# A change to a kernel

A Trainium2 kernel in raw Bass. Each change is traced through the code before it is run; then its result is given, and at the end why.

## The inputs

From the reference program:

~~~python
kernel_name = 'mk_decoder_postln_d2_seqx_r4_f7ab2e'
~~~

The reference program's inputs, by name, type and shape:

~~~text
x: float32 [8, 256, 512]
ctx_2048: float32 [8, 256, 512]
L0_attn_Wq: float32 [512, 512]
L0_attn_Wk: float32 [512, 512]
L0_attn_Wv: float32 [512, 512]
L0_attn_Wo: float32 [512, 512]
L0_xattn_ssm_kernel: float32 [32, 512]
L0_xattn_D: float32 [32]
L0_ffn_weight: float32 [512, 512]
L0_ffn_norm_weight: float32 [512]
L1_attn_Wqkv: float32 [8192, 512]
L1_attn_Wz: float32 [4096, 512]
L1_attn_Wb: float32 [32, 512]
L1_attn_Wa: float32 [32, 512]
L1_attn_conv_w: float32 [8192, 4]
L1_attn_dt_bias: float32 [32]
L1_attn_A_log: float32 [32]
L1_attn_norm_w: float32 [128]
L1_attn_Wout: float32 [512, 4096]
L1_xattn_decay: float32 [1, 16, 1]
L1_ffn_W1: float32 [2048, 512]
L1_ffn_W2: float32 [512, 2048]
~~~

## The kernel

This version passes the check below. Parts that the changes do not touch are left out, as marked.

~~~python
import numpy as np
from contextlib import ExitStack
import concourse.bass as bass
from concourse import mybir
F32 = mybir.dt.float32
F16 = mybir.dt.float16
BF16 = mybir.dt.bfloat16
ALU = mybir.AluOpType
ACT = mybir.ActivationFunctionType
AX = mybir.AxisListType
ENG = mybir.EngineType
P = 128
B, S, D = 8, 256, 512
TOK = B * S
NT = TOK // P
KC = D // P
class Signal:
    def __init__(self, sem, per=0, step=1):
        self.sem, self.per, self.step = sem, per, step
    def at(self, k, unit=0):
        return unit * (self.per * self.step) + k * self.step
# ... lines 22 to 26 left out
class Parts:
# ... lines 28 to 34 left out
    def sb(self, name, shape, dt=F32):
        return self.ctx.enter_context(self.nc.sbuf_tensor(f"{self.stage}_{name}", shape, dt))
    def banks(self):
        return [self.ctx.enter_context(self.nc.psum_tensor(f"{self.stage}_bank{i}", [P, 512], F32))
# ... lines 39 to 46 left out
        self.loaded = {name: pt.counter(name + "_loaded", 0, 16) for name, _, _, _ in loads}
# ... lines 48 to 72 left out
def norm_stage(nc, X, name, guarded=False, square=None, product=None):
    with ExitStack() as ctx:
        pt = Parts(nc, name, ctx)
        sb = pt.sb
        st, mv = sb("st", [P, NT, 6]), sb("mv", [P, NT, 2])
        var, rs, t = sb("var", [P, NT]), sb("rs", [P, NT]), sb("t", [P, NT])
        nb = sb("nb", [P, NT])
        M, iM, ov = sb("M", [P, NT]), sb("iM", [P, NT]), sb("ov", [P, NT])
        mxs, gd, sca = pt.counter("max"), pt.counter("guard"), pt.counter("scaled")
        shift, sact, moved = pt.counter("shift"), pt.counter("scaled_act"), pt.counter("moments_act")
        by_act = NT if product else BY_ACT
        turned, multiplied = pt.counter("turned"), pt.counter("multiplied")
        if product:
            (ahead, ident), bank = product, pt.banks()
            R = ahead.to["R"]
        SA = STATS_BY_ACT
        junk, sm = sb("junk", [P, SA, D]), sb("sums", [P, 3, SA])
# ... lines 90 to 93 left out
        def _(dve):
# ... lines 95 to 141 left out
            if square is not None:
                ve.tensor_tensor(t[:, :], rs[:, :], rs[:, :], ALU.mult).then_inc(newton.sem, 1)
                dve.wait_ge(newton.sem, newton.at(4))
                ve.tensor_tensor(square[:, :], t[:, :], mv[:, :, 1], ALU.mult).then_inc(newton.sem, 1)
            ve.scalar_tensor_tensor(nb[:, :], mv[:, :, 0], -1.0, rs[:, :], ALU.mult, ALU.mult)\
                .then_inc(shift.sem, 1)
# ... lines 148 to 155 left out
        if product:
            @block.tensor
            def _(pe):
                pe.wait_ge(ahead.loaded["R"].sem, ahead.loaded["R"].at(1))
# ... lines 160 to 167 left out
        def _(act):
            nc.scalar.preload_act_table_set("natural_log_exp_and_others")
            if guarded:
                act.wait_ge(gd.sem, gd.at(2))
                for i in range(SA):
                    nc.scalar.activation(X[:, i, :], X[:, i, :], ACT.Copy, scale=iM[:, i:i + 1]).then_inc(sact.sem, 1)
# ... lines 174 to 179 left out
            nc.scalar.activation(sm[:, 1, :], sm[:, 0, :], ACT.Copy, scale=-1.0 / D).then_inc(squares.sem, 1)
            act.wait_ge(squares.sem, squares.at(1))
            for i in range(SA):
                nc.scalar.activation(junk[:, i, :], X[:, i, :], ACT.Square, bias=sm[:, 1, i:i + 1],
                                     accum_out=sm[:, 2, i:i + 1]).then_inc(squares.sem, 1)
            act.wait_ge(ve_.sem, ve_.at(1))
            nc.scalar.activation(t[:, :], var[:, :], ACT.Ln).then_inc(tab.sem, 1)
            act.wait_ge(tab.sem, tab.at(1))
            nc.scalar.activation(rs[:, :], t[:, :], ACT.Exp, scale=-0.5).then_inc(tab.sem, 1)
            act.wait_ge(shift.sem, shift.at(1))
            for i in range(by_act):
                nc.scalar.activation(X[:, i, :], X[:, i, :], ACT.Identity, bias=nb[:, i:i + 1],
                                     scale=rs[:, i:i + 1]).then_inc(out.sem, 1)
# ... lines 193 to 197 left out
def attn_uses():
    ahead = ["q0", "k0", "v0", "v1", "q1", "k1", "q2", "k2", "q3", "k3"]
# ... lines 200 to 208 left out
def attn_stage(nc, X, consts, ahead, x_dram, xT, WqT, WkT, WvT, WoT, ctxT, dec, decayed):
    with ExitStack() as ctx:
        pt = Parts(nc, "attn", ctx)
        sb, counter = pt.sb, pt.counter
# ... lines 213 to 217 left out
        SC = float(HD) ** -0.5
        W = {n: sb("w" + n, [P, KC, D]) for n in "qkv"}
        W["o"] = W["q"]
        Wh, Wl = ({n: sb(f"w{n}{part}", [P, KC, D], F16) for n in "qkvo"} for part in "hl")
        xt = sb("xt", [P, 2, KC, S])
# ... lines 223 to 225 left out
        ib, mneg = sb("ib", [P, P], BF16), sb("mneg", [P, 3, P], BF16)
        mx, nm = sb("mx", [P, 2, 2, 4]), sb("nm", [P, 2, 2, 4])
        rs, ri = sb("rs", [P, 2, 2, 4]), sb("ri", [P, 2, 4])
# ... lines 229 to 240 left out
        st, mv = sb("st", [P, NT, 6]), sb("mv", [P, NT, 2])
        var, rn, tn, nb = (sb(n, [P, NT]) for n in ("var", "rn", "tn", "nb"))
# ... lines 243 to 249 left out
        wo, add = counter("wout"), counter("added")
# ... lines 251 to 261 left out
        def _(sp):
            sp.dma_start(xt[:, 0, :, :], xT[:, :, 0:S]).then_inc(load[0].sem, 16)
            for n, src in zip("qkv", (WqT, WkT, WvT)):
                sp.dma_start(W[n][:, :, :], src).then_inc(wl[n].sem, 16)
            sp.dma_start(xt[:, 1, :, :], xT[:, :, S:2 * S]).then_inc(load[1].sem, 16)
# ... lines 267 to 270 left out
            def x_load(n):
                sp.wait_ge(xls.sem, xls.at(n - 1))
                sp.dma_start(xt[:, n % 2, :, :], xT[:, :, n * S:(n + 1) * S]).then_inc(load[n % 2].sem, 16)
# ... lines 274 to 295 left out
        def _(pool):
            gp = nc.gpsimd
            gp.memset(mneg[:, :, :], 0.0).then_inc(cst.sem, 1)
            gp.tensor_copy(ib[:, :], ident[:, :]).then_inc(cst.sem, 1)
# ... lines 300 to 420 left out
        def _(act):
            se = nc.scalar
            se.preload_act_table_set("natural_log_exp_and_others")
            def weight_high(n):
                act.wait_ge(wl[n].sem, wl[n].at(1))
                se.activation(flat(Wh[n][:, :, :]), flat(W[n][:, :, :]), ACT.Copy, scale=WS).then_inc(wh[n].sem, 1)
            def x_high(n):
# ... lines 428 to 430 left out
                se.activation(flat(x16[:, n % 2, :, :]), flat(xt[:, n % 2, :, :]), ACT.Copy).then_inc(xhs.sem, 1)
            def take(i):
# ... lines 433 to 443 left out
                se.activation(dst, src, ACT.Copy, scale=1.0 / WS).then_inc(pc.sem, 1)
            def exps(j):
# ... lines 446 to 448 left out
                for r in range(4):
                    se.activation(pr[:, j % 2, r, P:3 * P], sc4[:, r, P:3 * P], ACT.Exp, bias=nm[:, j % 2, 1, r:r + 1],
                                  scale=SC, accum_out=rs[:, j % 2, 1, r:r + 1])
                    last = se.activation(pr[:, j % 2, r, 0:P], sc4[:, r, 0:P], ACT.Exp,
                                         bias=nm[:, j % 2, 0, r:r + 1], scale=SC,
                                         accum_out=rs[:, j % 2, 0, r:r + 1])
                last.then_inc(ex.sem, 1)
            def acopy(j):
                act.wait_ge(av.sem, av.at(j + 1))
                se.activation(ah[:, j % KC, :], vb[:, 0:S], ACT.Copy).then_inc(ahs.sem, 1)
            def ctx_square(p):
                act.wait_ge(cload[p % 2].sem, cload[p % 2].at(p // 2 + 1))
                se.activation(ctx2[:, p % 2, :], ctx2[:, p % 2, :], ACT.Square).then_inc(csq.sem, 1)
# ... lines 462 to 467 left out
            def norm_root(n):
                t = slice(2 * n, 2 * n + 2)
                act.wait_ge(vars_.sem, vars_.at(n + 1))
                se.activation(tn[:, t], var[:, t], ACT.Ln).then_inc(ln.sem, 1)
                act.wait_ge(ln.sem, ln.at(n + 1))
                se.activation(rn[:, t], tn[:, t], ACT.Exp, scale=-0.5).then_inc(root.sem, 1)
# ... lines 474 to 508 left out
        def _(dve):
            ve = nc.vector
            def reciprocals(j):
# ... lines 512 to 514 left out
                ve.reciprocal(ri[:, :, :], rs[:, j % 2, :, :]).then_inc(rec.sem, 1)
            def maxima(j):
                dve.wait_ge(sc.sem, sc.at(j + 1))
                ve.tensor_reduce(mx[:, j % 2, 1, :], sc4[:, :, P:3 * P], AX.X, ALU.max).then_inc(mxs.sem, 1)
                ve.tensor_reduce(mx[:, j % 2, 0, :], sc4[:, :, 0:P], AX.X, ALU.max).then_inc(mxs.sem, 1)
                dve.wait_ge(mxs.sem, mxs.at(2 * j + 2))
                ve.tensor_scalar(nm[:, j % 2, :, :], mx[:, j % 2, :, :], -SC, None, ALU.mult).then_inc(nms.sem, 1)
# ... lines 522 to 530 left out
            def x_low(n):
                dve.wait_ge(xhs.sem, xhs.at(n + 1))
                ve.tensor_tensor(flat(xlow[:, n % 2, :, :]), flat(xt[:, n % 2, :, :]), flat(x16[:, n % 2, :, :]),
                                 ALU.subtract).then_inc(xls.sem, 1)
            def alow(j):
                dve.wait_ge(ahs.sem, ahs.at(j + 1))
                ve.tensor_tensor(al[:, j % KC, :], vb[:, 0:S], ah[:, j % KC, :], ALU.subtract).then_inc(als.sem, 1)
# ... lines 538 to 557 left out
            def norm_stats(n):
                for i in (2 * n, 2 * n + 1):
                    dve.wait_ge(add.sem, add.at(i + 1))
                    ve.bn_stats(st[:, i, :], X[:, i, :]).then_inc(stats.sem, 1)
                for i in (2 * n, 2 * n + 1):
                    dve.wait_ge(stats.sem, stats.at(i + 1))
                    ve.bn_aggr(mv[:, i, :], st[:, i, :]).then_inc(mom.sem, 1)
                dve.wait_ge(mom.sem, mom.at(2 * n + 2))
                t = slice(2 * n, 2 * n + 2)
                ve.tensor_scalar(var[:, t], mv[:, t, 1], 1e-5, None, ALU.add).then_inc(vars_.sem, 1)
# ... lines 568 to 610 left out
CH, HR = 32, 8
HW = 12
# ... lines 613 to 616 left out
def conv_stage(nc, X, consts, ahead, kpad, dskip, kp_dram, chunks, ternary, wscales):
    with ExitStack() as ctx:
        pt = Parts(nc, "conv", ctx)
        sb, counter = pt.sb, pt.counter
        bank = pt.banks()
        ident = consts["ident"]
        C = ahead.to["C"]
# ... lines 624 to 635 left out
        kadd, xt, xc = counter("kadd"), counter("xt"), counter("xc")
# ... lines 637 to 639 left out
        wf = sb("wf", [P, 3, D])
        wt = spare[:, 0:D].bitcast(BF16).rearrange("p (a d) -> p a d", a=2)
# ... lines 642 to 662 left out
        def toeplitz(h):
            return bass.AP(kp_dram.tensor, h * PADK, [[1, P], [1, D]])
# ... lines 665 to 700 left out
        def _(pool):
# ... lines 702 to 709 left out
            pool.wait_ge(ahead.loaded["C"].sem, ahead.loaded["C"].at(1))
            pool.wait_ge(zero.sem, zero.at(1))
            pool.wait_ge(xc.sem, xc.at(KC * 4))
# ... lines 713 to 742 left out
        def _(pe):
            te = nc.tensor
            for j in range(KC * 4):
                kc, tg = j // 4, j % 4
                if j >= 4:
                    pe.wait_ge(xc.sem, xc.at(j - 3))
# ... lines 749 to 751 left out
                last.then_inc(xt.sem, 1)
# ... lines 753 to 777 left out
        def _(act):
            for j in range(KC * 4):
                kc, tg = j // 4, j % 4
                act.wait_ge(xt.sem, xt.at(j + 1))
                dst = xT[:, kc, :].rearrange("p (t r) -> p t r", r=HW)[:, tg * 64:(tg + 1) * 64, :]
                src = bank[j % 4][:, :].rearrange("p (t r) -> p t r", r=HR)
                nc.scalar.activation(dst[:, :, 0:HR], src, ACT.Copy)
                nc.scalar.activation(dst[:, :, HR:HW], src[:, :, 0:HW - HR], ACT.Copy).then_inc(xc.sem, 1)
            act.sem_inc(g["yc"].sem, 2 * g["yc"].per)
            def weight_sum(c):
# ... lines 788 to 792 left out
                nc.scalar.activation(wt[:, c % 2, :], wf[:, c % 3, :], ACT.Abs, accum_out=wpart[:, c:c + 1])\
                    .then_inc(wused.sem, 1)
            def weight_totals():
                act.wait_ge(wused.sem, wused.at(NC_))
                for m in range(3):
                    if m:
                        act.wait_ge(wsum.sem, wsum.at(m))
                    nc.scalar.activation(wt[:, 0, 0:len(of[m])], wpart[:, of[m][0]:of[m][-1] + 1], ACT.Identity,
                                         accum_out=wtot[:, 0, m:m + 1]).then_inc(wsum.sem, 1)
            def weight_ternary(c):
# ... lines 803 to 808 left out
                nc.scalar.activation(wf[:, n % 3, :], wf[:, n % 3, :], ACT.Identity, bias=magic[:, 0:1],
                                     scale=wscale[:, 1, m:m + 1]).then_inc(wround.sem, 1)
# ... lines 811 to 813 left out
                nc.scalar.activation(wt[:, c % 2, :], wf[:, n % 3, :], ACT.Sign, bias=magic[:, 1:2])\
                    .then_inc(wused.sem, 1)
            for h in range(CH):
                act.wait_ge(g["mm"].sem, g["mm"].at(1, h + 2))
                act.wait_ge(g["pp"].sem, g["pp"].at(3, h))
                nc.scalar.activation(ys[:, h % 2, :], bank[4 * (h % 2)][:, 0:PAIRS], ACT.Copy)\
# ... lines 820 to 827 left out
        def _(dve):
            ve = nc.vector
            dve.wait_ge(xc.sem, xc.at(KC * 4))
# ... lines 831 to 862 left out
            for m in range(3):
                size = len(of[m]) * P * D
# ... lines 865 to 875 left out
def ffn0_stage(nc, X, consts, ahead, normw, square):
    with ExitStack() as ctx:
        pt = Parts(nc, "ffn0", ctx)
        sb, counter = pt.sb, pt.counter
        bank = pt.banks()
        ident = consts["ident"]
        wq, wscale = ahead.to["W"], ahead.to["scale"]
        gam = sb("gam", [P, D])
        xn = sb("xn", [P, NT, D])
        v, t, r = (sb(n, [P, NT]) for n in ("v", "t", "r"))
        mx = sb("mx", [P, NT])
        sc = sb("sc", [P, 8])
        xq = sb("xq", [P, 4, D], BF16)
        xqT = sb("xqT", [P, 4, KC, P], BF16)
        ib = sb("ib", [P, P], BF16)
        ld = counter("load", 0, 16)
        names = ("v", "tab", "nt", "xn", "xg", "mx", "gm", "sc", "q1", "q2", "tr", "tc", "mm", "add", "ib")
# ... lines 893 to 898 left out
        def _(pool):
            gp = nc.gpsimd
            gp.tensor_copy(ib[:, :], ident[:, :]).then_inc(g["ib"].sem, 1)
            pool.wait_ge(g["mx"].sem, g["mx"].at(NT + 1))
            gp.partition_all_reduce(sc[:, 1:2], sc[:, 0:1], P, bass.bass_isa.ReduceOp.max).then_inc(g["gm"].sem, 1)
        @block.scalar
        def _(act):
            s_ = nc.scalar
            s_.preload_act_table_set("natural_log_exp_and_others")
            act.wait_ge(g["v"].sem, g["v"].at(1))
            s_.activation(t[:, :], v[:, :], ACT.Ln).then_inc(g["tab"].sem, 1)
            act.wait_ge(g["tab"].sem, g["tab"].at(1))
            s_.activation(r[:, :], t[:, :], ACT.Exp, scale=-0.5).then_inc(g["tab"].sem, 1)
            for i in range(NT):
# ... lines 913 to 915 left out
                s_.activation(xqT[:, i % 4, :, :].rearrange("p a b -> p (a b)"),
                              bank[i % 2][:, 0:256].bitcast(BF16), ACT.Copy).then_inc(g["tc"].sem, 1)
        @block.vector
        def _(dve):
# ... lines 920 to 932 left out
            for i in range(NT):
                dve.wait_ge(g["xn"].sem, g["xn"].at(i + 1))
                ve.tensor_reduce(mx[:, i:i + 1], xn[:, i, :], AX.X, ALU.max, apply_absolute_value=True)\
                    .then_inc(g["mx"].sem, 1)
            dve.wait_ge(g["mx"].sem, g["mx"].at(NT))
            ve.tensor_reduce(sc[:, 0:1], mx[:, :], AX.X, ALU.max).then_inc(g["mx"].sem, 1)
# ... lines 939 to 943 left out
            dve.wait_ge(ahead.loaded["scale"].sem, ahead.loaded["scale"].at(1))
# ... lines 945 to 948 left out
            def quantise(i):
# ... lines 950 to 954 left out
                ve.tensor_scalar(xq[:, i % 4, :], xn[:, i, :], MAGIC, 127.0, ALU.subtract, ALU.min).then_inc(g["q2"].sem, 1)
# ... lines 956 to 962 left out
                                            ALU.add).then_inc(g["add"].sem, 1)
        @block.tensor
        def _(pe):
            te = nc.tensor
            pe.wait_ge(g["ib"].sem, g["ib"].at(1))
            for i in range(NT + 1):
                if i < NT:
# ... lines 970 to 972 left out
                    for kc in range(KC):
                        last = te.transpose(bank[i % 2][:, kc * 64:(kc + 1) * 64].bitcast(BF16),
                                            xq[:, i % 4, kc * P:(kc + 1) * P], ib[:, :])
                    last.then_inc(g["tr"].sem, 1)
                j = i - 1
                if j >= 0:
                    pe.wait_ge(g["tc"].sem, g["tc"].at(j + 1))
                    pe.wait_ge(ahead.loaded["W"].sem, ahead.loaded["W"].at(1))
                    if j >= 4:
                        pe.wait_ge(g["add"].sem, g["add"].at(j - 3))
                    for kc in range(KC):
                        last = te.matmul(bank[4 + j % 4][:, :], xqT[:, j % 4, kc, :], wq[:, kc, :], start=(kc == 0),
                                         stop=(kc == KC - 1))
                    last.then_inc(g["mm"].sem, 1)
def ffn1_stage(nc, X, consts, ahead, mv):
    with ExitStack() as ctx:
        pt = Parts(nc, "ffn1", ctx)
        sb, counter = pt.sb, pt.counter
        bank = pt.banks()
        ident = consts["ident"]
        FF = ahead.to["W1"].shape[2]
        FC = FF // P
        NB = FF // 512
        w1q, w2q, wscale = ahead.to["W1"], ahead.to["W2"], ahead.to["scale"]
        ib = sb("ib", [P, P], BF16)
        mx, inv, tok = (sb(n, [P, 2, NT]) for n in ("mx", "inv", "tok"))
# ... lines 999 to 1011 stand in the diff
            gp.tensor_copy(ib[:, :], ident[:, :]).then_inc(g["ib"].sem, 1)
        @block.scalar
        def _(act):
            s_ = nc.scalar
            s_.preload_act_table(ACT.Silu)
            def up(t):
                for n in range(NB):
                    act.wait_ge(g["m1"].sem, g["m1"].at(n + 1, t))
                    if t >= 2 and n == 0:
                        act.wait_ge(g["hq"].sem, g["hq"].at(2, t - 2))
                    s_.activation(h[:, t % 2, n * 512:(n + 1) * 512], bank[n][:, :], ACT.Silu,
                                  scale=tok[:, 0, t:t + 1]).then_inc(g["sl"].sem, 1)
            def xcopy(t):
                act.wait_ge(g["xt"].sem, g["xt"].at(1, t))
                if t >= 2:
                    act.wait_ge(g["m1"].sem, g["m1"].at(4, t - 2))
# ... lines 1028 to 1046 stand in the diff
            def scales(part, t, src, m, sig):
                k = 0
                ve.tensor_scalar(mx[:, part, t:t + 1], mx[:, part, t:t + 1], 1e-5, 1.0 / 127.0, ALU.max, ALU.mult)\
                    .then_inc(sig.sem, 1)
                dve.wait_ge(sig.sem, sig.at(1, t))
                ve.reciprocal(inv[:, part, t:t + 1], mx[:, part, t:t + 1]).then_inc(sig.sem, 1)
                ve.tensor_scalar(tok[:, part, t:t + 1], mx[:, part, t:t + 1], wscale[:, 0, m + 1:m + 2],
                                 None, ALU.mult).then_inc(sig.sem, 1)
                dve.wait_ge(sig.sem, sig.at(3, t))
            def quantise_x(t):
                ve.tensor_reduce(mx[:, 0, t:t + 1], X[:, t, :], AX.X, ALU.max, apply_absolute_value=True)\
                    .then_inc(g["mx"].sem, 1)
                dve.wait_ge(g["mx"].sem, g["mx"].at(1, t))
                scales(0, t, None, 0, g["inv"])
                xx = xf[:, t % 2, :]
                ve.tensor_scalar(xx, X[:, t, :], inv[:, 0, t:t + 1], MAGIC, ALU.mult, ALU.add)\
                    .then_inc(g["x1"].sem, 1)
                dve.wait_ge(g["x1"].sem, g["x1"].at(1, t))
                if t >= 2:
                    dve.wait_ge(g["xt"].sem, g["xt"].at(1, t - 2))
                ve.tensor_scalar(xq[:, t % 2, :], xx, MAGIC, 127.0, ALU.subtract, ALU.min).then_inc(g["x1"].sem, 1)
            def quantise_h(t):
                dve.wait_ge(g["sl"].sem, g["sl"].at(4, t))
                hh = h[:, t % 2, :]
                ve.tensor_reduce(mx[:, 1, t:t + 1], hh, AX.X, ALU.max, apply_absolute_value=True)\
                    .then_inc(g["hx"].sem, 1)
                dve.wait_ge(g["hx"].sem, g["hx"].at(1, t))
                scales(1, t, None, 1, g["hs"])
                ve.tensor_scalar(hh, hh, inv[:, 1, t:t + 1], MAGIC, ALU.mult, ALU.add).then_inc(g["hq"].sem, 1)
                dve.wait_ge(g["hq"].sem, g["hq"].at(1, t))
# ... lines 1077 to 1102 stand in the diff
            pe.wait_ge(g["ib"].sem, g["ib"].at(1))
            def turned_x(t):
                pe.wait_ge(g["x1"].sem, g["x1"].at(2, t))
                if t >= 1:
                    pe.wait_ge(g["xc"].sem, g["xc"].at(1, t - 1))
                for kc in range(KC):
                    last = te.transpose(bank[4][:, kc * 64:(kc + 1) * 64].bitcast(BF16),
                                        xq[:, t % 2, kc * P:(kc + 1) * P], ib[:, :])
                last.then_inc(g["xt"].sem, 1)
            turned_x(0)
            pe.wait_ge(ahead.loaded["W1"].sem, ahead.loaded["W1"].at(1))
            for t in range(NT + 2):
                if t < NT:
                    pe.wait_ge(g["xc"].sem, g["xc"].at(1, t))
                    for n in range(NB):
                        if t >= 1:
                            pe.wait_ge(g["sl"].sem, g["sl"].at(n + 1, t - 1))
                        for kc in range(KC):
                            last = te.matmul(bank[n][:, :], xqT[:, t % 2, kc, :], w1q[:, kc, n * 512:(n + 1) * 512],
                                             start=(kc == 0), stop=(kc == KC - 1))
                        last.then_inc(g["m1"].sem, 1)
# ... lines 1124 to 1152 stand in the diff
CS = 1.0 / (XS * WS)
LEVELS = 7
SLOTS = 14
JOBS = [("w3", -2), ("q", 2), ("k", 2), ("v0", 2), ("z0", 0), ("v1", 2), ("z1", 0),
        ("w0", -1), ("w1", -1), ("w2", -1)]
PIECES = {"z": 24, "w": 6, "q": 12, "k": 12, "v": 12}
AT = {job: i for i, (job, _) in enumerate(JOBS)}
QKV = {"q": 0, "k": 1, "v0": 2, "v1": 3}
OUT = (3, 4)
ROOM = [8, 7, 7, 6, 7, 8, 7, 8, 9, 6, 7, 6, 6, 99]
def fill_plan():
    todo = [(j, m) for j, (job, _) in enumerate(JOBS) for m in range(PIECES[job[0]])]
    plan = []
    for room in ROOM:
        plan.append([])
        while todo and room > 0:
            j, m = todo.pop(0)
            plan[-1].append((j, m))
            room -= 0.5 if JOBS[j][0][0] == "z" else 1.0
# ... lines 1172 to 1175 left out
        self.add = add
# ... lines 1177 to 1187 left out
def delta_stage(nc, X, consts, WbaT, dtb, alog, Wqkv, Wz, Wout, convw, normw, gt_dram):
    with ExitStack() as ctx:
        pt = Parts(nc, "delta", ctx)
        sb, counter = pt.sb, pt.counter
        bank = pt.banks()
# ... lines 1193 to 1199 left out
        oh, ol = sb("oh", [P, 2, D], F16), sb("ol", [P, 2, D], F16)
# ... lines 1201 to 1234 left out
        for name, per in dict(
# ... lines 1236 to 1238 left out
            pa=7, px=5, pd=6, pm=7, xc=5, xt=7, xir=1, xti=1,
# ... lines 1240 to 1359 left out
        def _(pool):
# ... lines 1361 to 1402 left out
            def turn(it):
# ... lines 1404 to 1431 left out
                def squares_low(i):
                    after("sq", i + 1, 2)
                    gp.tensor_tensor(sql[:, i, :], sq[:, i, :], high_half(i), ALU.subtract).then_inc(g["sql"].sem, 1)
                def products_low(i):
                    after("fh", i + 1, 2)
                    gp.tensor_tensor(Fl[:, :, 1 - i, :], by_half(i), Fh[:, :, 1 - i, :], ALU.subtract)\
# ... lines 1438 to 1471 left out
                def split_low(n):
# ... lines 1473 to 1478 left out
                    gp.tensor_tensor(split_to(n, it.u(1), 1), LA[:, :, split_from[n]:split_from[n] + P],
                                     split_to(n, it.u(1), 0), ALU.subtract).then_inc(g["alo"].sem, 1)
# ... lines 1481 to 1489 left out
                def low_L(c):
# ... lines 1491 to 1493 left out
                    gp.tensor_tensor(Ll16[:, :, :].rearrange("p (q c) i -> p q c i", c=2)[:, :, c, :],
                                     LA[:, :, L00 - P * c:L00 - P * c + P],
                                     Lt16[:, par, :, :].rearrange("p (q c) i -> p q c i", c=2)[:, :, c, :],
                                     ALU.subtract).then_inc(g["ll"].sem, 1)
# ... lines 1498 to 1510 left out
        def _(act):
            sc = nc.scalar
            sc.preload_act_table_set("natural_log_exp_and_others")
            for j in range(KC * 4):
                kc, tg = j // 4, j % 4
                act.wait_ge(pro["t"].sem, pro["t"].at(j + 1))
                sc.activation(xh[:, kc, tg * 512:(tg + 1) * 512], bank[j % 4][:, :], ACT.Copy, scale=XS)\
# ... lines 1518 to 1520 left out
            def high(name, c, kh):
                act.wait_ge(w_load[name].sem, w_load[name].at(1, kh))
                sc.activation(chunk(name, c, 1), chunk(name, c, 0), ACT.Copy, scale=split_scale(name))\
                    .then_inc(w_hi[name].sem, 1)
            def conv_weights(kh):
                act.wait_ge(w_load["c"].sem, w_load["c"].at(1, kh))
                sc.activation(cw[:, :], st_c[:, :], ACT.Copy, scale=CS).then_inc(w_c.sem, 1)
# ... lines 1528 to 1531 left out
            for n in range(2):
                act.wait_ge(pro["ws"].sem, pro["ws"].at(4 + 3 * n))
                sc.activation(ex, ab, ACT.Exp, scale=-1.0).then_inc(pro["sp"].sem, 1)
                act.wait_ge(pro["sp"].sem, pro["sp"].at(2 + 2 * n))
                sc.activation(lnn, ex, ACT.Ln, bias=1.0).then_inc(pro["sp"].sem, 1)
# ... lines 1537 to 1544 left out
            def turn(it):
# ... lines 1546 to 1548 left out
                def decays(b_, off):
# ... lines 1550 to 1553 left out
                    for v_ in range(2):
                        q = 2 * b_ + v_
                        sc.activation(EL[:, q, 0:256], EL[:, q, 0:256], ACT.Exp,
                                      bias=cju[:, 2 * b_, v_:v_ + 1]).then_inc(g["e"].sem, 1)
                        sc.activation(EL[:, q, 256:384], EL[:, q, 256:384], ACT.Exp,
                                      bias=cju[:, 2 * b_ + 1, v_:v_ + 1]).then_inc(g["e"].sem, 1)
                def output_squares(c, off):
# ... lines 1561 to 1566 left out
                    for q in range(4):
                        m = 2 * q + c
                        sc.activation(og[:, m, :], bank[OUT[c]][:, q * P:(q + 1) * P], ACT.Square,
                                      accum_out=so[:, m:m + 1]).then_inc(g["so"].sem, 1)
                def output_norm():
# ... lines 1572 to 1576 left out
                    sc.activation(rn[:, :], lr[:, :], ACT.Exp, scale=-0.5).then_inc(g["rn0"].sem, 1)
                def output_scaled(b_):
# ... lines 1579 to 1582 left out
                    for c in range(2):
                        for q in (2 * b_, 2 * b_ + 1):
                            m = 2 * q + c
                            sc.activation(og[:, m, :], bank[OUT[c]][:, q * P:(q + 1) * P], ACT.Copy,
                                          scale=rn[:, m:m + 1]).then_inc(g["ogs"].sem, 1)
# ... lines 1588 to 1594 left out
                def level_x(lvl, off):
# ... lines 1596 to 1598 left out
                    sc.activation(left(Xi[:, :, :], lvl), comp(bank[5], lvl), ACT.Copy).then_inc(g["xc"].sem, 1)
                def first_answer(k):
# ... lines 1601 to 1604 left out
                    sc.activation(flat(W16[:, k, :, :]), src[:, :], ACT.Copy).then_inc(g["u0"].sem, 1)
                def products_high(i):
# ... lines 1607 to 1610 left out
                    sc.activation(Fh[:, :, 1 - i, :], by_half(i), ACT.Copy).then_inc(g["fh"].sem, 1)
# ... lines 1612 to 1621 left out
                def token_major(b_):
# ... lines 1623 to 1629 left out
                    for c in range(2):
                        last = sc.activation(v4[:, :, c, :], src[:, :, c, :], ACT.Copy,
                                             scale=sk[:, 2 * b_ + c:2 * b_ + c + 1])
# ... lines 1633 to 1652 left out
                def silu_job(job):
# ... lines 1654 to 1658 left out
                    if i < 2:
# ... lines 1660 to 1662 left out
                        sc.activation(sq[:, i, :], F[:, i, :], ACT.Square).then_inc(g["sq"].sem, 1)
# ... lines 1664 to 1670 left out
                def key_norm():
# ... lines 1672 to 1676 left out
                    sc.activation(sk[:, :], lk[:, :], ACT.Exp, scale=0.5).then_inc(g["sk"].sem, 1)
# ... lines 1678 to 1744 left out
        def _(dve):
# ... lines 1746 to 1759 left out
            def low(name, c, kh):
                dve.wait_ge(w_hi[name].sem, w_hi[name].at(c + 1, kh))
                ve.scalar_tensor_tensor(chunk(name, c, 2), chunk(name, c, 0), split_scale(name), chunk(name, c, 1),
                                        ALU.mult, ALU.subtract).then_inc(w_lo[name].sem, 1)
# ... lines 1764 to 1796 left out
            def turn(it):
# ... lines 1798 to 1822 left out
                def level_xt(lvl, off):
                    if not it.has(off):
                        return
                    if lvl == 0:
# ... lines 1827 to 1830 left out
                        ve.tensor_tensor(half(XT[:, par, :, :]), half(Lt16[:, par, :, :]), bc(first[:, :], 1, 8),
                                         ALU.mult).then_inc(g["xt"].sem, 1)
                        return
                    after("pd", lvl, off)
                    ve.tensor_copy(right(XT[:, it.u(off) % 2, :, :], lvl), comp(bank[7], lvl))\
                        .then_inc(g["xt"].sem, 1)
# ... lines 1837 to 1894 left out
                def second_chunk():
# ... lines 1896 to 1899 left out
                    ve.tensor_tensor(t16[:, :, :], v2, heads(bank[2]), ALU.subtract).then_inc(g["t16"].sem, 1)
                    ve.tensor_tensor(v2, v2, heads(bank[2]), ALU.subtract).then_inc(g["t2"].sem, 1)
# ... lines 1902 to 1987 left out
        def _(pe):
# ... lines 1989 to 2025 left out
            def turn(it):
# ... lines 2027 to 2045 left out
                def piece(j, m):
# ... lines 2047 to 2061 left out
                    if kind == "z":
                        sub, r = m // 12, m % 12
                        kc, part = r // 3, r % 3
                        tok = (4 * u + 2 * int(job[1]) + sub) * P
                        xx, ww = ((xh, zh), (xl, zh), (xh, zl))[part]
                        ins = te.matmul(bk[:, sub * 256:(sub + 1) * 256], xx[:, kc, tok:tok + P], ww[:, kc, :],
# ... lines 2068 to 2076 left out
                    else:
                        kc, part = m // 3, m % 3
                        tok = u * 512
                        ww, xx = ((qkvh, xh), (qkvh, xl), (qkvl, xh))[part]
                        ins = te.matmul(bk[:, :], ww[:, QKV[job], kc, :], xx[:, kc, tok:tok + 512],
# ... lines 2082 to 2088 left out
                def level_a(lvl, off):
# ... lines 2090 to 2098 left out
                    else:
                        after("xc", lvl - 1, off)
# ... lines 2101 to 2106 left out
                def level_b(lvl, off):
                    if not it.has(off):
                        return
                    xt = XT[:, it.u(off) % 2, :, :]
                    after("pm", lvl + 1, off)
                    after("xt", lvl, off)
# ... lines 2113 to 2115 left out
                    rhs = lambda m: right(xt, lvl)[:, m, :, :]
                    if lvl < LEVELS - 1:
                        for m in range(8):
                            last = te.matmul(comp(bank[5], lvl)[:, m, :, :], xt[:, m, :],
# ... lines 2120 to 2192 left out
                def answer(c, k):
                    if not it.has(0):
                        return
                    if k == 0 and c == 0:
                        after("v16", 1, 0)
                        after("xt", 7, 0)
# ... lines 2199 to 2298 left out
                fill(13)
            turns(turn)
HALVES = (range(0, 7), range(7, NT))
def last_norm_stage(nc, X, mv, out):
    with ExitStack() as ctx:
        pt = Parts(nc, "last", ctx)
        var, rs, t, nb = (pt.sb(n, [P, NT]) for n in ("var", "rs", "t", "nb"))
        variance, tab, newton, shift = (pt.counter(n) for n in ("var", "tab", "newton", "shift"))
        by_act, by_dve = (pt.counter(n) for n in ("by_act", "by_dve"))
        stored = pt.counter("stored", 0, 16)
        block = ctx.enter_context(nc.Block())
        @block.sync
        def _(sp):
            for n in range(len(HALVES[1])):
                for tiles, done in zip(HALVES, (by_act, by_dve)):
                    if n < len(tiles):
                        sp.wait_ge(done.sem, done.at(n + 1))
                        sp.dma_start(out[:, tiles[n], :], X[:, tiles[n], :]).then_inc(stored.sem, 16)
            sp.wait_ge(stored.sem, stored.at(NT))
# ... lines 2318 to 2324 stand in the diff
            ve.scalar_tensor_tensor(t[:, :], t[:, :], -0.5, var[:, :], ALU.mult, ALU.mult).then_inc(newton.sem, 1)
# ... lines 2326 to 2335 stand in the diff
            nc.scalar.preload_act_table_set("natural_log_exp_and_others")
            act.wait_ge(variance.sem, variance.at(1))
            nc.scalar.activation(t[:, :], var[:, :], ACT.Ln).then_inc(tab.sem, 1)
            act.wait_ge(tab.sem, tab.at(1))
            nc.scalar.activation(rs[:, :], t[:, :], ACT.Exp, scale=-0.5).then_inc(tab.sem, 1)
            act.wait_ge(shift.sem, shift.at(1))
            for i in HALVES[0]:
                nc.scalar.activation(X[:, i, :], X[:, i, :], ACT.Identity, bias=nb[:, i:i + 1],
                                     scale=rs[:, i:i + 1]).then_inc(by_act.sem, 1)
def weight_chunks(a):
    ff = a["W1"].shape[2]
    return [(0, a["W0"][:, k, :]) for k in range(KC)] \
        + [(1, a["W1"][:, k, n * D:(n + 1) * D]) for k in range(KC) for n in range(ff // D)] \
        + [(2, a["W2"][:, k, :]) for k in range(ff // P)]
def decoder(nc, a, out):
    filters = nc.dram_tensor("filters", (CH, PADK), F32, kind="Internal").ap()
    g_rows = nc.dram_tensor("g_rows", (NVH, TOK), F32, kind="Internal").ap()
    decayed = nc.dram_tensor("decayed", (P, KC, TOK), F32, kind="Internal").ap()
    ternary = nc.dram_tensor("ternary", (P, len(weight_chunks(a)), D), BF16, kind="Internal").ap()
    wscales = nc.dram_tensor("wscales", (P, 2, 3), F32, kind="Internal").ap()
    with ExitStack() as ctx:
        X = ctx.enter_context(nc.sbuf_tensor("X", [P, NT, D], F32))
        consts = make_consts(nc, ctx)
        with ExitStack() as nxt:
            ahead = Ahead(nc, "conv", nxt, [("C", [P, KC, B * CH * HW], a["ctx_rev"], F32)], begun=False)
            attn_stage(nc, X, consts, ahead, a["x"].rearrange("b (h p) d -> p (b h) d", p=P), a["xT"], a["WqT"],
                       a["WkT"], a["WvT"], a["WoT"], a["ctxT"], a["decay"], decayed)
            conv_stage(nc, X, consts, ahead, a["filters"], a["dskip"], filters, weight_chunks(a),
                       ternary, wscales)
        with ExitStack() as nxt:
            ahead = Ahead(nc, "ffn0", nxt, [("W", [P, KC, D], ternary[:, 0:KC, :], BF16),
                                            ("scale", [P, 2, 3], wscales, F32)])
            square = nxt.enter_context(nc.sbuf_tensor("square", [P, NT], F32))
            norm_stage(nc, X, "norm1", square=square)
            ffn0_stage(nc, X, consts, ahead, a["gamma"], square)
# ... lines 2371 to 2373 left out
        with ExitStack() as nxt:
            ahead = Ahead(nc, "decay", nxt, [("R", [P, KC, TOK], decayed, F32)])
            norm_stage(nc, X, "norm3", product=(ahead, consts["ident"]))
        with ExitStack() as nxt:
            ff = a["W1"].shape[2]
            up, down = ternary[:, KC:KC + KC * ff // D, :], ternary[:, KC + KC * ff // D:, :]
            ahead = Ahead(nc, "ffn1", nxt, [("W1", [P, KC, ff], up.rearrange("p (k n) d -> p k (n d)", k=KC), BF16),
                                            ("W2", [P, ff // P, D], down, BF16),
                                            ("scale", [P, 2, 3], wscales, F32)])
            moments = nxt.enter_context(nc.sbuf_tensor("moments", [P, NT, 2], F32))
            norm_stage(nc, X, "norm4", guarded=True)
            ffn1_stage(nc, X, consts, ahead, moments)
            last_norm_stage(nc, X, moments, out.rearrange("b (h p) d -> p (b h) d", p=P))
def layouts(i):
# ... lines 2388 to 2399 left out
    out = {
# ... lines 2401 to 2413 left out
        "Wout": i["L1_attn_Wout"].reshape(D, NKH, 2, DK).transpose(1, 3, 2, 0).reshape(NKH, DK, 2 * D),
        "conv_w": by_key_head(i["L1_attn_conv_w"]).transpose(0, 2, 1, 3).reshape(NKH, DK, 16),
        "norm_w": i["L1_attn_norm_w"].reshape(DK, 1),
        "decay": _np.repeat(i["L1_xattn_decay"].reshape(-1), D // 16).reshape(KC, P).T,
        "W1": weights(i["L1_ffn_W1"]), "W2": weights(i["L1_ffn_W2"]),
    }
    return {k: _np.ascontiguousarray(v) for k, v in out.items()}
def kernel(**inputs):
# ... lines 2422 to 2428 left out
    out = nc.dram_tensor("out_0", (B, S, D), F32, kind="ExternalOutput").ap()
# ... lines 2430 to 2432 left out
~~~

## The check

Each version is built for the chip and then run in the instruction-level simulator with its race detector on. The run must end, and the outputs must be finite and agree with the reference within bounds. A version can fail by a data race, a semaphore race, a deadlock, NaN or inf, wrong values, a read of memory that it has not written, or a refusal by the build. The simulator fills memory that was never written with NaN and refuses most reads of bytes that still belong to an earlier tile.

## Change 1, to the kernel above

~~~diff
--- before.py
+++ after.py
@@ -999,13 +999,17 @@
         xf, xq = sb("xf", [P, 2, D]), sb("xq", [P, 2, D], BF16)
         xqT = sb("xqT", [P, 2, KC, P], BF16)
         h = sb("h", [P, 2, FF])
-        st = sb("st", [P, 2, 6])
+        total, junk = sb("total", [P, NT]), sb("junk", [P, 2, D])
         hq = sb("hq", [P, 2, FF], BF16)
         hqT = sb("hqT", [P, 2, FC, P], BF16)
         g = {n: counter(n, c) for n, c in dict(
-            ib=1, mx=1, inv=3, x1=2, xt=1, xc=1, m1=4, sl=4, st=1, mo=1,
+            ib=1, mx=1, inv=3, x1=2, xt=1, xc=1, m1=4, sl=4, st=3,
             hx=1, hs=3, hq=2, ht=4, hc=4, m2=1, add=1).items()}
         block = ctx.enter_context(nc.Block())
+        def turned_h(n):
+            return bank[5][:, (n % 2) * 256:(n % 2 + 1) * 256]
+        def down(j):
+            return bank[6 + j % 2][:, :]
         @block.gpsimd
         def _(pool):
             gp = nc.gpsimd
@@ -1028,19 +1032,32 @@
                 s_.activation(xqT[:, t % 2, :, :].rearrange("p a b -> p (a b)"),
                               bank[4][:, 0:256].bitcast(BF16), ACT.Copy).then_inc(g["xc"].sem, 1)
             xcopy(0)
-            for t in range(NT + 1):
+            def moments(t):
+                act.wait_ge(g["add"].sem, g["add"].at(1, t))
+                if t >= 1:
+                    act.wait_ge(g["st"].sem, g["st"].at(3, t - 1))
+                s_.activation(junk[:, 0, :], X[:, t, :], ACT.Identity, accum_out=total[:, t:t + 1])\
+                    .then_inc(g["st"].sem, 1)
+                act.wait_ge(g["st"].sem, g["st"].at(1, t))
+                s_.activation(mv[:, t, 0:1], total[:, t:t + 1], ACT.Copy, scale=-1.0 / D).then_inc(g["st"].sem, 1)
+                act.wait_ge(g["st"].sem, g["st"].at(2, t))
+                s_.activation(junk[:, 1, :], X[:, t, :], ACT.Square, bias=mv[:, t, 0:1], accum_out=mv[:, t, 1:2])\
+                    .then_inc(g["st"].sem, 1)
+            for t in range(NT + 4):
                 if t < NT:
                     up(t)
                 if t + 1 < NT:
                     xcopy(t + 1)
                 j = t - 1
-                if j >= 0:
+                if 0 <= j < NT:
                     for n in range(4):
                         act.wait_ge(g["ht"].sem, g["ht"].at(n + 1, j))
                         if j >= 2 and n == 0:
                             act.wait_ge(g["m2"].sem, g["m2"].at(1, j - 2))
                         s_.activation(hqT[:, j % 2, 4 * n:4 * n + 4, :].rearrange("p a b -> p (a b)"),
-                                      bank[5 + n % 2][:, 0:256].bitcast(BF16), ACT.Copy).then_inc(g["hc"].sem, 1)
+                                      turned_h(n).bitcast(BF16), ACT.Copy).then_inc(g["hc"].sem, 1)
+                if t >= 4:
+                    moments(t - 4)
         @block.vector
         def _(dve):
             ve = nc.vector
@@ -1077,26 +1094,18 @@
                 if t >= 2:
                     dve.wait_ge(g["ht"].sem, g["ht"].at(4, t - 2))
                 ve.tensor_scalar(hq[:, t % 2, :], hh, MAGIC, 127.0, ALU.subtract, ALU.min).then_inc(g["hq"].sem, 1)
-            def moments(t):
-                dve.wait_ge(g["add"].sem, g["add"].at(1, t))
-                ve.bn_stats(st[:, t % 2, :], X[:, t, :]).then_inc(g["st"].sem, 1)
-                dve.wait_ge(g["st"].sem, g["st"].at(1, t))
-                ve.bn_aggr(mv[:, t, :], st[:, t % 2, :]).then_inc(g["mo"].sem, 1)
             dve.wait_ge(ahead.loaded["scale"].sem, ahead.loaded["scale"].at(1))
             quantise_x(0)
-            for t in range(NT + 2):
+            for t in range(NT + 3):
                 if t + 1 < NT:
                     quantise_x(t + 1)
                 if 0 <= t - 1 < NT:
                     quantise_h(t - 1)
-                j = t - 2
-                if j >= 1:
-                    moments(j - 1)
+                j = t - 3
                 if j >= 0:
                     dve.wait_ge(g["m2"].sem, g["m2"].at(1, j))
-                    ve.scalar_tensor_tensor(X[:, j, :], bank[7][:, :], tok[:, 1, j:j + 1], X[:, j, :], ALU.mult,
+                    ve.scalar_tensor_tensor(X[:, j, :], down(j), tok[:, 1, j:j + 1], X[:, j, :], ALU.mult,
                                             ALU.add).then_inc(g["add"].sem, 1)
-            moments(NT - 1)
         @block.tensor
         def _(pe):
             te = nc.tensor
@@ -1124,29 +1133,31 @@
                 if t + 1 < NT:
                     turned_x(t + 1)
                 j = t - 1
-                if 0 <= j < NT:
-                    pe.wait_ge(g["hq"].sem, g["hq"].at(2, j))
-                    for n in range(4):
+                k = t - 2
+                for n in range(4):
+                    if 0 <= j < NT:
+                        if n == 0:
+                            pe.wait_ge(g["hq"].sem, g["hq"].at(2, j))
                         if n >= 2:
                             pe.wait_ge(g["hc"].sem, g["hc"].at(n - 1, j))
                         elif j >= 1:
                             pe.wait_ge(g["hc"].sem, g["hc"].at(n + 3, j - 1))
                         for i in range(4):
                             c = 4 * n + i
-                            last = te.transpose(bank[5 + n % 2][:, i * 64:(i + 1) * 64].bitcast(BF16),
+                            last = te.transpose(turned_h(n)[:, i * 64:(i + 1) * 64].bitcast(BF16),
                                                 hq[:, j % 2, c * P:(c + 1) * P], ib[:, :])
                         last.then_inc(g["ht"].sem, 1)
-                if 0 <= j < NT:
-                    if j >= 1:
-                        pe.wait_ge(g["add"].sem, g["add"].at(1, j - 1))
-                    else:
-                        pe.wait_ge(ahead.loaded["W2"].sem, ahead.loaded["W2"].at(1))
-                    for c in range(FC):
-                        if c % 4 == 0:
-                            pe.wait_ge(g["hc"].sem, g["hc"].at(c // 4 + 1, j))
-                        last = te.matmul(bank[7][:, :], hqT[:, j % 2, c, :], w2q[:, c, :], start=(c == 0),
-                                         stop=(c == FC - 1))
-                    last.then_inc(g["m2"].sem, 1)
+                    if 0 <= k < NT:
+                        if n == 0 and k >= 2:
+                            pe.wait_ge(g["add"].sem, g["add"].at(1, k - 2))
+                        if n == 0 and k == 0:
+                            pe.wait_ge(ahead.loaded["W2"].sem, ahead.loaded["W2"].at(1))
+                        pe.wait_ge(g["hc"].sem, g["hc"].at(n + 1, k))
+                        for c in range(4 * n, 4 * n + 4):
+                            last = te.matmul(down(k), hqT[:, k % 2, c, :], w2q[:, c, :], start=(c == 0),
+                                             stop=(c == FC - 1))
+                        if n == 3:
+                            last.then_inc(g["m2"].sem, 1)
 NKH, NVH, DK = 16, 32, 128
 NU = NKH * 4
 XS, WS = 16.0, 256.0
@@ -2318,7 +2329,7 @@
         @block.vector
         def _(dve):
             ve = nc.vector
-            ve.tensor_scalar(var[:, :], mv[:, :, 1], 1e-5, None, ALU.add).then_inc(variance.sem, 1)
+            ve.tensor_scalar(var[:, :], mv[:, :, 1], 1.0 / D, 1e-5, ALU.mult, ALU.add).then_inc(variance.sem, 1)
             dve.wait_ge(tab.sem, tab.at(2))
             ve.tensor_tensor(t[:, :], rs[:, :], rs[:, :], ALU.mult).then_inc(newton.sem, 1)
             dve.wait_ge(newton.sem, newton.at(1))
@@ -2326,10 +2337,9 @@
             dve.wait_ge(newton.sem, newton.at(2))
             ve.scalar_tensor_tensor(rs[:, :], t[:, :], 1.5, rs[:, :], ALU.add, ALU.mult).then_inc(newton.sem, 1)
             dve.wait_ge(newton.sem, newton.at(3))
-            ve.scalar_tensor_tensor(nb[:, :], mv[:, :, 0], -1.0, rs[:, :], ALU.mult, ALU.mult)\
-                .then_inc(shift.sem, 1)
+            ve.tensor_tensor(nb[:, :], mv[:, :, 0], rs[:, :], ALU.mult).then_inc(shift.sem, 1)
             for i in HALVES[1]:
-                ve.tensor_scalar(X[:, i, :], X[:, i, :], mv[:, i, 0:1], rs[:, i:i + 1], ALU.subtract, ALU.mult)\
+                ve.tensor_scalar(X[:, i, :], X[:, i, :], mv[:, i, 0:1], rs[:, i:i + 1], ALU.add, ALU.mult)\
                     .then_inc(by_dve.sem, 1)
         @block.scalar
         def _(act):
~~~

### Trace

1. The hunks, in order.
- ffn1 allocations: `st` goes; `total` [P, 16] and `junk` [P, 2, 512] come in; counter `st` gets 3 per tile, `mo` goes; `turned_h(n)` names one half of `bank[5]`, `down(j)` names `bank[6 + j % 2]`.
- ScalarE: new `moments(t)` on `X`, `junk`, `total`, `mv`, `g["st"]`, `g["add"]`; loop to NT + 4; the `hqT` copy reads `turned_h(n)`.
- VectorE: `moments` removed; loop to NT + 3; the add lags by 3 and reads `down(j)`.
- TensorE: transposes of tile j = t − 1 write `turned_h(n)`, interleaved with down matmuls of tile k = t − 2 into `down(k)`.
- last norm: `var` scaled by 1/D.
- last norm: `nb` loses the −1, and the VectorE tiles use `ALU.add`.

2. Bank 5, bytes. `turned_h(0)` and `turned_h(2)` are fp32 columns 0:256, bytes 0 to 1023. `turned_h(1)` and `turned_h(3)` are columns 256:512, bytes 1024 to 2047. Each transpose fills 64 columns, four fill a half, on all 128 partitions. Same-byte reuse: with `hc` at 4 per tile, `at(n - 1, j)` for n = 2 is 4j + 1, the copy (0, j), which read that half. For n = 0, `at(3, j - 1)` is the copy (2, j − 1). For n = 1, `at(4, j - 1)` is the copy (3, j − 1). Every transpose group follows the last reader of its own bytes.

3. Bank 5, as a bank. Is a TensorE write into one half ordered against the ScalarE read of the other half? In the passing code n % 2 chose between banks 5 and 6; now both halves lie in one bank, in all four quadrants.
- t = 1 (j = 0, k = −1): n = 0 waits `hq` ≥ 2, writes columns 0:256 and raises `ht` to 1. ScalarE, past `act.wait_ge(g["ht"].sem, g["ht"].at(n + 1, j))`, may read columns 0:256. For n = 1 neither `if n >= 2` nor `elif j >= 1` holds and the k block is skipped, so four transposes into columns 256:512 follow with no wait at all.
- t = 6 (j = 5, k = 4): n = 0 raises `ht` to 21. The k block waits `add` ≥ 3 and `hc.at(1, 4)` = 17. n = 1 waits `hc.at(4, 4)` = 20. The copy (0, 5) is the one that makes `hc` 21, and nothing waits for 21 until n = 2. At n = 2 the wait is 21, while the copy (1, 5), value 22, is reading the other half.
- t = 16 (j = 15): n = 1 waits 60, the copy (0, 15) makes 61.

The interleaved matmuls only delay the next transposes; their `hc` waits concern tile k, one tile older. The Trainium skill's page "PSUM — Partial Sum Buffer" states that two engines on one bank and quadrant collide even at different addresses, that a TensorE write against a ScalarE read raises the collision error, and that guarding must go by bank and quadrant. No printed wait separates transposes (n + 1, j) from the copy (n, j). This is an unordered PSUM bank conflict, first present at j = 0.

4. Banks 6 and 7. The group for tile k runs c = 0 to 15 with `start=(c == 0)`, and the transposes between its parts go to bank 5, so its written-bits stay intact. Before starting, `add.at(1, k - 2)` = k − 1 covers the VectorE read of the same bank. For k = 0 and 1 no earlier user of these banks exists in this stage, as the transposes left bank 6. The add of tile j reads `down(j)` after `m2` ≥ j + 1, while TensorE writes the other bank. The loop `range(NT + 2)` reaches k = 15 at t = 17. This place closes.

5. `hqT` slots. The copy (0, j) overwrites slot j % 2 after `m2.at(1, j - 2)`, attached to the last matmul of tile j − 2, and matmuls complete in order. The matmuls of part n wait `hc.at(n + 1, k)`. W2 is waited for at k = 0, n = 0. Both directions are covered.

6. A cycle of waits? At ScalarE trip t, the copy (0, t − 1) needs `m2` of tile t − 3, raised in TensorE trip t − 1, whose `hc` waits concern copies of ScalarE trips t − 1 and earlier. TensorE trip t needs `add` of tile t − 4, done in VectorE trip t − 1, which needs `m2` of tile t − 4 from TensorE trip t − 2. It also needs `hq` of tile t − 1 from VectorE trip t, which needs `sl` of tile t − 1 (ScalarE trip t − 1), `ht` of tile t − 3, and `xt` of tile t − 1. `moments(t - 4)` needs the add of VectorE trip t − 1, which follows `quantise_h(t - 2)`, needing `up(t - 2)`. `xcopy(t + 1)` needs `turned_x(t + 1)`, issued before the h transposes of that trip. All waits point to earlier trips or earlier positions; no cycle forms.

7. `moments` on ScalarE. t runs 0 to 15 over trips 4 to 19. `X[:, t, :]` is read after `add` ≥ t + 1, and no later write to it occurs in the stage. `total[:, t]` is written before `st` ≥ 3t + 1, then read; `mv[:, t, 0]` is read as bias after 3t + 2; `junk` is reused after `st.at(3, t - 1)` = 3t. `total` and both `mv` columns are first written here by the instructions themselves, in the operand forms of `norm_stage`. The page "ScalarE: Activation LUTs" has copy and identity in every set and says the compiler back end puts a table load before an activation that needs one; whether Square shares Silu's set the Trainium skill does not say. The removed VectorE `moments` took only its own `add` and `st` waits with it.

8. Values. `mv[:, t, 0]` = −mean, `mv[:, t, 1]` = sum of (x − mean)². `var` = sum/512 + 1e-5, `nb` = −mean · rs, and the VectorE tiles compute (x + (−mean)) · rs. The signs agree with the old result. In the last norm, the dependence of the `by_dve` instructions on `rs` stays behind `newton.at(3)`. The stage boundary is the end of the block, as before.

9. Space. `junk` adds 4096 bytes and `total` 64 per partition, less 48 for `st`; the growth is small and the total cannot be formed from the printed lines.

10. Weighing. Steps 4 to 8 close: accumulation, slots, waits and arithmetic hold. The one fault found is step 3, where the wait chain was sized for two banks and now guards two halves of bank 5. It is missing from the semaphore order on every schedule, starting at t = 1 with transposes (1, 0) against the copy (0, 0). The remaining doubt is whether the detector compares by bank or only by bytes; the check names bank conflicts among data races. The forecast is a data race on `bank[5]` between TensorE and ScalarE.

Verdict before the run: it fails with a data race (chance of passing: 10 in 100).

### Result

The version failed with a data race.

~~~text
PsumBankConflict: PSUM bank conflict (core 0): Activation READ(ffn1_bank5) and the earlier PE WRITE(ffn1_bank5) both use PSUM bank 5, partitions 0-31, and nothing orders them: the earlier instruction is PE instruction #27983 and engine Activation is only synchronized with PE instructions through #27979.
Prior Instruction I-59658 :  PE Matmult out=[dt.bfloat16@ffn1_bank5_set+896:[[1024, 128], [1, 128]]] in=[dt.bfloat16@ffn1_ib_set:[[128, 128], [1, 128]], dt.bfloat16@ffn1_hq_set+896:[[4096, 128], [1, 128]]] start_tensor_calc=True stop_tensor_calc=True is_transpose=True tile_size=(128, 128) tile_position=(0, 0)  update:S[ffn1_ht]++1
Current Instruction I-58775 : ACT Activation wait:S[ffn1_ht]>=1 out=[dt.bfloat16@ffn1_hqT_set:[[4096, 128], [1, 512]]] in=[dt.bfloat16@ffn1_bank5_set:[[1024, 128], [1, 512]], 0, 1, 0] func=ActivationFunctionType.Copy  update:S[ffn1_hc]++1
~~~

## Trying a fix

Step 3 found this. The PE write at `ffn1_bank5_set+896`, #27983, is the last transpose of n = 1, j = 0; Activation's `ht` ≥ 1 orders it only after #27979. Each transpose group must wait for the immediately preceding `hc` copy, since `turned_h` has only bank 5.

~~~diff
--- before.py
+++ after.py
@@ -1139,8 +1139,8 @@
                         if n == 0:
                             pe.wait_ge(g["hq"].sem, g["hq"].at(2, j))
-                        if n >= 2:
-                            pe.wait_ge(g["hc"].sem, g["hc"].at(n - 1, j))
+                        if n >= 1:
+                            pe.wait_ge(g["hc"].sem, g["hc"].at(n, j))
                         elif j >= 1:
-                            pe.wait_ge(g["hc"].sem, g["hc"].at(n + 3, j - 1))
+                            pe.wait_ge(g["hc"].sem, g["hc"].at(4, j - 1))
                         for i in range(4):
                             c = 4 * n + i
~~~

Before group (n, j), `hc` must now reach 4j + n, so every earlier read of bank 5 has ended. The new risk is a wait cycle, but copy (n - 1, j) needs only `ht` already raised, `m2` of tile j - 2 and earlier waits of its own queue. The interleaved matmuls need older copies. Allocations stay unchanged. Activation table handling and values of the new moments remain the smaller doubts. Chance of passing: 88 in 100.

The patched version passed the check.

The pass confirms that the new waits order bank 5 and bring in no deadlock; the patched version was not run on a chip. They cure the fault and add no needless order while one bank serves both halves. Given up is the overlap of transposes (n, j) with the copy (n - 1, j), and for n = 0 with the copy (3, j - 1). Alternating banks 5 and 6, with the down product only in bank 7, would be another fix, but the matmuls of tile k would then have to wait for the add of tile k - 1. In the cause, "orders it only after #27979" is true of the copy, not of the write.

## Why change 1 failed

The deciding rule, from the Trainium skill's page "PSUM — Partial Sum Buffer" and applied by the message, is that accesses of two engines to one bank and quadrant need an order whatever the address.

Before the change, `bank[5 + n % 2]` alternated banks, so the same `hc` waits covered the last reader of the whole bank.

A chip would be harmed when the accesses overlap: the page reports a collision error and wrong data for the reader (not run).

The trace in hindsight. Step 3 decided it and named the reported pair. Its counts 17, 20, 21, 60 and 61 recount correctly. One clause of step 10 is false: the check as printed lists data races but does not name bank conflicts among them. The message settles that step's doubt: between two engines' accesses to PSUM the detector compares by bank and partitions, not by bytes. The row length 4096 of `hq`, two slots of 2048, confirms the c = 0 to 15 of step 4. The patched version keeps the rest of the change, so the waits of steps 4 to 6 and the arithmetic of steps 7 and 8 hold in the simulator, and the space of step 9 sufficed. Step 8's stage boundary and the per-tile reading of `counter(n, c)` rested on left-out lines.

To carry over. When a change folds two alternating PSUM buffers into halves of one bank, recheck every wait against the last access by another engine to that bank and quadrant, not to the same bytes. A wait that lags by two groups leaves the write of one half unordered against the read of the other.
